# A change to a kernel

A Trainium2 kernel in Tile for eight cores. Each change is traced through the code before it is run; then its result is given, and at the end why.

## The inputs

From the reference program:

~~~python
kernel_name = 'mk_sandwich_d1_jaxref_r8_a65bbf'
~~~

The reference program's inputs, by name, type and shape, before any split over the cores:

~~~text
L0_attn_x: bfloat16 [4, 512, 256]
L0_attn_Wq: bfloat16 [256, 256]
L0_attn_Wk: bfloat16 [256, 256]
L0_attn_Wv: bfloat16 [256, 256]
L0_attn_Wo: bfloat16 [256, 256]
L0_ffn_gate_w: bfloat16 [16, 256]
L0_ffn_expert_gate_up: bfloat16 [16, 352, 256]
L0_ffn_expert_down: bfloat16 [16, 256, 176]
L0_ffn_shared_gate_up: bfloat16 [1408, 256]
L0_ffn_shared_down: bfloat16 [256, 704]
L0_ffn_shared_gate_vec: bfloat16 [1, 256]
~~~

## The kernel

This version passes the check below. Parts that the changes do not touch are left out, as marked.

~~~python
import numpy as np
from concourse import mybir
import concourse.bass as bass
F16 = mybir.dt.float16
BF = mybir.dt.bfloat16
F32 = mybir.dt.float32
I32 = mybir.dt.int32
ACT = mybir.ActivationFunctionType
ALU = mybir.AluOpType
EPS = 1e-5
G8 = [list(range(8))]
NT = 28
def input_shard_spec():
    return {
        "L0_attn_x": (("core_a", "core_b"), None, None),
        "L0_ffn_expert_gate_up": (("core_a", "core_b", "hbm"), None, None),
        "L0_ffn_expert_down": (("core_a", "core_b", "hbm"), None, None),
    }
def _constants():
    ident = np.eye(128, dtype=np.float32)
    perm = np.zeros((128, 256), np.float32)
    for hd in range(8):
        for d in range(16):
            perm[16 * hd + d, 32 * hd + d] = 1.0
            if d % 2 == 0:
                perm[16 * hd + d + 1, 32 * hd + 16 + d] = -1.0
            else:
                perm[16 * hd + d - 1, 32 * hd + 16 + d] = 1.0
    r = np.arange(128)
# ... lines 30 to 41 left out
    for p in range(128):
        d = p % 32
        tab[p] = cos[:, d // 2] if d < 16 else sin[:, (d - 16) // 2]
    by_half = []
    for h in range(2):
# ... lines 47 to 50 left out
class _Plan:
    LAT = 0.17
    FREES = 30.0
    DUR_FREE = {"big": 3, "one": 1, "two": 1}
    def __init__(self):
        self.ops = []
    def add(self, eng, dur, fn, deps=(), alloc=None, free=None, at=0.0, bias=0.0):
        op = {"e": eng, "d": dur, "fn": fn, "deps": [d for d in deps if d is not None], "alloc": alloc, "free": free, "at": at, "b": bias, "i": len(self.ops)}
        self.ops.append(op)
        return op
    def order(self):
        ops = self.ops
        users = [[] for _ in ops]
        for o in ops:
            for d in o["deps"]:
                users[d["i"]].append(o)
        for o in reversed(ops):
            o["rank"] = o["d"] + o["b"] + max([u["rank"] + self.LAT for u in users[o["i"]]], default=0.0)
        busy = {}
        freed = {k: [0.0] * n for k, n in self.DUR_FREE.items()}
        taken = {k: 0 for k in self.DUR_FREE}
        left = list(ops)
        done = []
        while left:
            best = {}
            for o in left:
                if any("t1" not in d for d in o["deps"]):
                    continue
                t = max([o["at"], busy.get(o["e"], 0.0)] + [d["t1"] + (self.LAT if d["e"] != "P" or o["e"] != "P" else 0.0) for d in o["deps"]])
                k = o["alloc"]
                if k:
                    if taken[k] >= len(freed[k]):
                        continue
                    t = max(t, freed[k][taken[k]] + self.LAT)
                best.setdefault(o["e"], []).append((t, o))
            assert best, "no step can start"
            pick = None
            for e, c in best.items():
                t0 = min(t for t, _ in c)
                t, o = max(((t, o) for t, o in c if t <= t0 + 0.05), key=lambda x: (x[1]["rank"] + (self.FREES if x[1]["free"] else 0.0), -x[1]["i"]))
                if pick is None or t < pick[0]:
                    pick = (t, o)
            t, o = pick
            o["t0"], o["t1"] = t, t + o["d"]
            busy[o["e"]] = o["t1"]
            if o["alloc"]:
                taken[o["alloc"]] += 1
            if o["free"]:
                freed[o["free"]].append(o["t1"])
            left.remove(o)
            done.append(o)
        done.sort(key=lambda o: o["t0"])
        return done
def kernel(tc, ins, outs):
    nc = tc.nc
    ET = mybir.EngineType
    with tc.manual_schedule(engines={ET.PE, ET.Activation, ET.DVE}):
        _body(tc, nc, ins, outs)
SUM_LO, SUM_HI = 1e-25, 1e30
NEG = -3.0e38
def _body(tc, nc, ins, outs):
    ET = mybir.EngineType
    c1_np, c2_np, tab_np, hq_np = _constants()
    c1_d = nc.inline_tensor(c1_np, name="c1")
# ... lines 115 to 119 left out
    with tc.sbuf_pool(name="sb", bufs=1) as sb, tc.sbuf_pool(name="wk", bufs=3) as wk, \
            tc.psum_pool(name="ps", bufs=1) as ps:
        def big(name):
            return ps.tile([128, 2, 512], F32, name=name, tag="big", bufs=3)
        def one(name, tag="one"):
            return ps.tile([128, 512], F32, name=name, tag=tag, bufs=1)
        nc.scalar.preload_act_table_set("natural_log_exp_and_others")
        xt = [sb.tile([128, 2, 256], BF, name="xt%d" % t) for t in range(2)]
        c1 = sb.tile([128, 384], F16, name="c1")
        c2 = sb.tile([128, 216], F16, name="c2")
        tab = sb.tile([128, 512], F16, name="tab")
        wn = {nm: sb.tile([128, 2, 256], BF, name="w" + nm) for nm in ("k", "q", "v", "o")}
        def load_x(t):
            nc.sync.dma_start(out=xt[t][:], in_=x_d[0, 256 * t:256 * t + 256, :].rearrange("(j p) d -> p j d", p=128))
        def load_w(nm, eng):
            eng.dma_start(out=wn[nm][:], in_=ins["L0_attn_W" + nm].rearrange("(b p) i -> p b i", p=128))
# ... lines 136 to 142 left out
        warm = sb.tile([128, 512], BF, name="warm")
        nc.vector.memset(warm[:], 0.0)
        pid = nc.sync.partition_id()
        h = nc.sync.snap(pid % 2)
        hq = sb.tile([128, 320], F16, name="hq")
        nc.sync.dma_start(out=hq[:], in_=hq_d[bass.ds(h, 1)].rearrange("o p c -> (o p) c"))
        dve_h = nc.vector.snap(nc.vector.partition_id() % 2)
        cnt = sb.tile([128, 2], F32, name="cnt")
        onec = sb.tile([128, 1], F32, name="onec")
        flag = sb.tile([1, 1], I32, name="flag")
        an = [sb.tile([128, 16, 32], F16, name="an%d" % t) for t in range(2)]
        aT = [sb.tile([128, 4, 128], F16, name="aT%d" % t) for t in range(2)]
        wop = sb.tile([128, 2, 16, 32], BF, name="wop")
# ... lines 156 to 159 left out
        VA = [sb.tile([128, 2, 16, 32], F16, name="VA%d" % t) for t in range(2)]
        eps = sb.tile([128, 1], F32, name="eps")
        nc.gpsimd.memset(eps[:], EPS)
        nc.gpsimd.dma_start(out=c2[:], in_=c2_d[:, :])
        for t in range(2):
            nc.vector.memset(VA[t][:, :, :, 16:32], 0.0)
            nc.vector.memset(VA[t][:, :, :, 16:17], 1.0)
        gnat = sb.tile([88, 8, 256], BF, name="gnat")
        snat = sb.tile([88, 2, 256], BF, name="snat")
        dnat = sb.tile([128, 2, 2, 176], BF, name="dnat")
        sdnat = sb.tile([128, 2, 96], BF, name="sdnat")
        xq = sb.tile([128, 2, 256], BF, name="xq")
        gw = sb.tile([17, 256], BF, name="gw")
# ... lines 173 to 182 left out
        GS = sb.tile([128, 16, 4, 6], BF, name="GS")
        GA = [sb.tile([128, 16, 4, 11], BF, name="GA%d" % i) for i in range(2)]
        D = [sb.tile([128, 256], BF, name="D%d" % i) for i in range(4)]
        nc.gpsimd.memset(GS[:, 8:16, :, 5], 0.0)
        dre = sb.tile([128, 2, 22, 2, 8], BF, name="dre")
        perm = c1[:, 0:256]
        ident = c1[:, 256:384]
        fold = c2[:, 0:128]
        p88 = c2[0:88, 128:216]
        mask = hq[:, 256:320]
        T = {}
        pl = _Plan()
        add = pl.add
        GB = 25.0
        NSTIR = 0
        U = 1.0 / 2.0
        def pe(cols):
            return cols * U / 1000.0
        def wtile(shape, dt, name, bufs=3):
            return wk.tile(shape, dt, name=name, tag=name, bufs=bufs)
        kept = {}
        def ptile(shape, dt, name):
            if name not in kept:
                kept[name] = sb.tile(shape, dt, name=name)
            return kept[name]
        def rsqrt(var, key, dep):
            def s0():
                T[key, "v"] = ptile([128, 1], F32, "v_" + key)
                nc.vector.tensor_scalar(out=T[key, "v"][:], in0=var(), scalar1=EPS, scalar2=256.0, op0=ALU.add, op1=ALU.mult)
            def s1():
                T[key, 0] = ptile([128, 1], F32, "y0_" + key)
                nc.vector.tensor_scalar(out=T[key, 0][:].bitcast(I32), in0=T[key, "v"][:].bitcast(I32), scalar1=-0.5, scalar2=1597463007.0, op0=ALU.mult, op1=ALU.add)
            def sa(k):
                def f():
                    T[key, "a"] = ptile([128, 1], F32, "a%d_%s" % (k, key))
                    nc.vector.scalar_tensor_tensor(out=T[key, "a"][:], in0=T[key, k][:], scalar=T[key, "v"][:, 0:1], in1=T[key, k][:], op0=ALU.mult, op1=ALU.mult)
                return f
            def sy(k, c):
                def f():
                    T[key, k + 1] = ptile([128, 1], F32, "y%d_%s" % (k + 1, key))
                    nc.vector.scalar_tensor_tensor(out=T[key, k + 1][:], in0=T[key, "a"][:], scalar=c, in1=T[key, k][:], op0=ALU.subtract, op1=ALU.mult)
                return f
            o = add("V", 0.07, s0, [dep])
            o = add("V", 0.07, s1, [o])
            for k, c in ((0, 3.0), (1, 12.0)):
                o = add("V", 0.13, sa(k), [o])
                o = add("V", 0.07, sy(k, c), [o])
            return o
        def ln(src, key, deps):
            def s0():
                T[key, "bs"] = ptile([128, 6], F32, "bs_" + key)
                nc.vector.bn_stats(out=T[key, "bs"][:], in_=src())
            def s1():
                T[key, "mv"] = ptile([128, 2], F32, "mv_" + key)
                nc.vector.bn_aggr(out=T[key, "mv"][:], in_=T[key, "bs"][:])
            o = add("V", 0.335, s0, deps)
            o = add("V", 0.075, s1, [o])
            return rsqrt(lambda: T[key, "mv"][:, 1:2], key, o)
        xn = [sb.tile([128, 2, 256], F16, name="xn%d" % t) for t in range(2)]
        xnT = [sb.tile([128, 2, 256], F16, name="xnT%d" % t) for t in range(2)]
        wT = {nm: [sb.tile([128, 512], BF, name="wT%s%d" % (nm, i)) for i in range(2)] for nm in ("k", "q")}
        wvT = sb.tile([128, 2, 256], BF, name="wvT")
        KT = [[sb.tile([128, 2, 256], F16, name="KT%d%d" % (t, g)) for g in range(2)] for t in range(2)]
        QT = [sb.tile([128, 4, 128], F16, name="QT%d" % t) for t in range(2)]
        mv1 = [sb.tile([128, 2, 2], F32, name="mv1_%d" % t) for t in range(2)]
        QA = [sb.tile([128, 4, 128], F16, name="QA%d" % t) for t in range(2)]
        o_xnT = []
        for t in range(2):
            def stat(j, t=t):
                def f():
                    T["bsx", t, j] = wtile([128, 6], F32, "bs_x", 4)
                    nc.vector.bn_stats(out=T["bsx", t, j][:], in_=xt[t][:, j, :])
                return f
            def aggr(j, t=t):
                return lambda: nc.vector.bn_aggr(out=mv1[t][:, j, :], in_=T["bsx", t, j][:])
            def rs(t=t):
                lv = wtile([128, 2], F32, "lv", 2)
                nc.scalar.activation(out=lv[:], in_=mv1[t][:, :, 1], func=ACT.Ln, bias=eps[:, 0:1])
                T["rs", t] = wtile([128, 2], F32, "rsx", 2)
                nc.scalar.activation(out=T["rs", t][:], in_=lv[:], func=ACT.Exp, scale=-0.5)
            def app(j, t=t):
                return lambda: nc.vector.tensor_scalar(out=xn[t][:, j, :], in0=xt[t][:, j, :], scalar1=mv1[t][:, j, 0:1], scalar2=T["rs", t][:, j:j + 1],
                                                       op0=ALU.subtract, op1=ALU.mult)
            def xtr(t=t):
                T["xp", t] = big("xp")[:, 0, :].bitcast(F16)[:, 0:512].rearrange("p (a b) -> p a b", a=2)
                for jj in range(2):
                    for hh in range(2):
                        nc.tensor.transpose(T["xp", t][:, hh, 128 * jj:128 * jj + 128], xn[t][:, jj, 128 * hh:128 * hh + 128], ident)
            at = (2.4, 3.25)[t]
            st = [add("V", 0.335, stat(j), at=at) for j in range(2)]
            ag = [add("V", 0.075, aggr(j), [st[j]], bias=3.0) for j in range(2)]
            r = add("A", 0.45, rs, ag)
            ap = [add("V", 0.256, app(j), [r]) for j in range(2)]
            xp = add("P", pe(512), xtr, ap, alloc="big")
            o_xnT.append(add("V", 0.331, lambda t=t: nc.vector.tensor_copy(xnT[t][:], T["xp", t]), [xp], free="big"))
        o_wT = {}
        for nm in ("q", "k"):
            def mm(nm=nm):
                T["wp", nm] = big("wp")
                for ih in range(2):
                    for b in range(2):
                        nc.tensor.matmul(T["wp", nm][:, ih, 256 * b:256 * b + 256], lhsT=wn[nm][:, b, 128 * ih:128 * ih + 128], rhs=perm, start=True, stop=True)
            def cp(ih, nm=nm):
                return lambda: nc.scalar.copy(wT[nm][ih][:], T["wp", nm][:, ih, :])
            o = add("P", pe(1024), mm, at=(3.6 if nm == "q" else 4.0), alloc="big")
            c0 = add("A", 0.478, cp(0), [o])
            c1_ = add("A", 0.478, cp(1), [o, c0], free="big")
            o_wT[nm] = [c0, c1_]
        def wvm():
            T["wvp"] = one("wvp", "two")
            wvv = T["wvp"][:].bitcast(F16)
            for b in range(2):
                for ih in range(2):
                    nc.tensor.transpose(wvv[:, 256 * ih + 128 * b:256 * ih + 128 * b + 128], wn["v"][:, b, 128 * ih:128 * ih + 128].bitcast(F16), ident)
        o = add("P", pe(512), wvm, at=6.7, alloc="two", bias=30.0)
        o_wv = add("A", 0.478, lambda: nc.scalar.copy(wvT[:], T["wvp"][:].bitcast(BF)[:, 0:512].rearrange("p (a b) -> p a b", a=2)), [o], free="two")
        o_QT, o_KT, o_VA = [], [[], []], []
        def proj(nm, t):
            def half(hf_):
                def f():
                    if hf_ == 0:
                        T["pr", nm, t] = big(nm + "p")
                    for g in (2 * hf_, 2 * hf_ + 1):
                        for ih in range(2):
                            nc.tensor.matmul(T["pr", nm, t][:, g // 2, 256 * (g % 2):256 * (g % 2) + 256], lhsT=wT[nm][ih][:, 128 * g:128 * g + 128],
                                             rhs=xnT[t][:, ih, :], start=(ih == 0), stop=(ih == 1))
                return f
            a = add("P", pe(1024), half(0), o_wT[nm] + [o_xnT[t]], alloc="big")
            return add("P", pe(1024), half(1), [a])
        for t in range(2):
            def qmul(t=t):
                src = T["pr", "q", t][:].rearrange("p b (a c g) -> p g (b a) c", a=2, g=2)[:, bass.ds(dve_h, 1)].rearrange("p o a c -> p (o a) c")
                nc.vector.tensor_tensor(out=QA[t][:], in0=src, in1=hq[:, 128 * t:128 * t + 128].unsqueeze(1).to_broadcast([128, 4, 128]), op=ALU.mult)
            def qfold(t=t):
                T["qs", t] = one("qs")
                nc.tensor.matmul(T["qs", t][:], lhsT=fold, rhs=QA[t][:].rearrange("p a b -> p (a b)"), start=True, stop=True)
            def kmul(g, t=t):
                return lambda: nc.vector.tensor_tensor(out=KT[t][g][:], in0=T["pr", "k", t][:, g, :].rearrange("p (a c) -> p a c", a=2),
                                                       in1=tab[:, 256 * t:256 * t + 256].unsqueeze(1).to_broadcast([128, 2, 256]), op=ALU.mult)
            def vmm(t=t):
                T["vp", t] = one("vp")
                for j in range(2):
                    for ih in range(2):
                        nc.tensor.matmul(T["vp", t][:, 256 * j:256 * j + 256], lhsT=xnT[t][:, ih, 128 * j:128 * j + 128], rhs=wvT[:, ih, :], start=(ih == 0), stop=(ih == 1))
# ... lines 327 to 335 left out
        def shp():
            T["sp"] = one("sp_", "two")
            sv = T["sp"][:].bitcast(F16).rearrange("p (a b) -> p a b", a=2)
            for hh in range(2):
                for gu in range(2):
                    nc.tensor.transpose(sv[:, 0, 256 * hh + 88 * gu:256 * hh + 88 * gu + 88], snat[:, gu, 128 * hh:128 * hh + 128].bitcast(F16), ident[0:88, 0:88])
                nc.tensor.transpose(sv[0:96, 1, 128 * hh:128 * hh + 128], sdnat[:, hh, :].bitcast(F16), ident)
        def shc(hh):
            def f():
                ssrc = T["sp"][:].bitcast(BF).rearrange("p (a b) -> p a b", a=2)[:, 0, 256 * hh:256 * hh + 176].rearrange("p (g q) -> p g q", g=2)
                nc.vector.tensor_copy(GS[:, :, 2 * hh:2 * hh + 2, 0:5], ssrc[:, :, 0:80].rearrange("p g (m q) -> p q g m", m=5))
                nc.vector.tensor_copy(GS[:, 0:8, 2 * hh:2 * hh + 2, 5], ssrc[:, :, 80:88].rearrange("p g q -> p q g"))
            return f
        def shd():
            nc.vector.tensor_copy(D[3][0:96, :], T["sp"][:].bitcast(BF).rearrange("p (a b) -> p a b", a=2)[0:96, 1, 0:256])
# ... lines 351 to 354 left out
        def gph(hh):
            def f():
                T["gp", hh] = one("gp", "two")
                gv = T["gp", hh][:].bitcast(F16)
                for j in range(8):
                    nc.tensor.transpose(gv[:, 88 * j:88 * j + 88], gnat[:, j, 128 * hh:128 * hh + 128].bitcast(F16), p88)
            return f
        def gcp(grp, hh):
            def f():
                src = T["gp", hh][:].bitcast(BF)[:, 0:704].rearrange("p (j r e c) -> p r e j c", j=8, r=2, e=2)
                dst = GA[grp][:, :, 2 * hh:2 * hh + 2, :].rearrange("p (e j) g t -> p e j (g t)", e=2)
                nc.vector.tensor_copy(dst, src[:, grp])
            return f
# ... lines 368 to 373 left out
        def dcopy():
            for hh in range(2):
                nc.gpsimd.tensor_copy(dre[:, hh], dnat[:, hh].rearrange("p e (t j) -> p t e j", j=8))
        def dtr():
            T["dp"] = one("dp", "two")[:]
            dv = T["dp"].bitcast(F16)
            for gr in range(3):
                n = (128, 128, 96)[gr]
                for hh in range(2):
                    src = dre[:, hh].rearrange("p t e j -> p (t e j)")[:, 128 * gr:128 * gr + n].bitcast(F16)
                    nc.tensor.transpose(dv[0:n, 256 * gr + 128 * hh:256 * gr + 128 * hh + 128], src, ident)
            for hh in range(2):
                nc.tensor.transpose(dv[:, 768 + 32 * hh:768 + 32 * hh + 17], gw[:, 128 * hh:128 * hh + 128].bitcast(F16), ident[0:17, 0:17])
        def dcp(gr):
            n = (128, 128, 96)[gr]
            return lambda: nc.vector.tensor_copy(D[gr][0:n, :], T["dp"].bitcast(BF)[0:n, 256 * gr:256 * gr + 256])
        gwT = sb.tile([128, 2, 17], BF, name="gwT")
        o = add("G", 0.85, dcopy, at=6.4)
        o = add("P", pe(768), dtr, [o], alloc="two", bias=GB)
        def gwc():
            nc.vector.tensor_copy(gwT[:], T["dp"].bitcast(BF)[:, 768:832].rearrange("p (a b) -> p a b", a=2)[:, :, 0:17])
# ... lines 395 to 399 left out
        GSall = sb.tile([128, 8 * 16, 4, 6], BF, name="GSall")
        GAall = [sb.tile([128, 8 * 16, 4, 11], BF, name="GAall%d" % i) for i in range(2)]
        DS = sb.tile([128, 6, 256], BF, name="DS")
        DA = sb.tile([128, 8, 256], BF, name="DA")
        DB = sb.tile([128, 8, 256], BF, name="DB")
        DC = sb.tile([128, 6, 256], BF, name="DC")
        def send_weights():
            gpat = "R p c -> S p R c"
            dpat = "R (t p) f -> S (R p) t f"
            def gop(dst, src):
                return (dst[:].rearrange("p (r q) a t -> p r (q a t)", r=8), src[:].rearrange("p q a t -> p (q a t)"), gpat, dst)
            sends = [gop(GSall, GS), (DS[:], D[3][0:96, :], dpat, DS), gop(GAall[0], GA[0]), (DA[:], D[0][:], dpat, DA),
                     gop(GAall[1], GA[1]), (DB[:], D[1][:], dpat, DB), (DC[:], D[2][0:96, :], dpat, DC)]
            with tc.collective(replica_groups=G8, shared_outs=[s_[3][:] for s_ in sends], sems=7) as cc:
                incs = [cc.remote_dma_broadcast_einops(d, s_, remote_sem=cc.sems[i], repeat=pat, sizes={"p": 16} if pat is dpat else None) for i, (d, s_, pat, _) in enumerate(sends)]
                for i, s_ in enumerate(sends):
                    cc.wait_inc(cc.sems[i], incs[i], acquire=[s_[3][:]])
        nop = lambda: None
        x_GS = add("X", 2.1, nop, [o_GS])
# ... lines 419 to 425 left out
        def w_gu(t, k, hh):
            if t >= 22:
                return GSall[:, :, 2 * hh + k, t - 22]
            return GAall[t // 11][:, :, 2 * hh + k, t % 11]
        def w_d(t):
            if t >= 22:
                return DS[:, t - 22, :]
            return (DA, DB, DC)[t // 8][:, t % 8, :]
        def x_up(t):
            return x_GS if t >= 22 else (x_G0, x_G1)[t // 11]
        def x_down(t):
            return x_DS if t >= 22 else (x_DA, x_DB, x_DC)[t // 8]
        WoT = sb.tile([128, 4, 256], BF, name="WoT")
        def wpad():
            nc.gpsimd.tensor_copy(wop[:, :, :, 0:16], wn["o"][:].rearrange("p b (h d) -> p b h d", d=16))
        def wom():
            T["op"] = one("op_", "two")
            ov = T["op"][:].bitcast(F16)
            for b in range(2):
                for g in range(4):
                    nc.tensor.transpose(ov[:, 256 * g + 128 * b:256 * g + 128 * b + 128], wop[:, b, 4 * g:4 * g + 4, :].rearrange("p h d -> p (h d)").bitcast(F16), ident)
        def woc():
            nc.vector.tensor_copy(WoT[:].rearrange("p a b -> p (a b)"), T["op"][:].bitcast(BF))
        o = add("G", 0.85, wpad, at=7.3)
        o = add("P", 0.5, wom, [o], alloc="two", bias=10.0)
        o_wo = add("V", 0.66, woc, [o], free="two")
        NB = {0: (128, 64), 1: (128, 128, 128, 64)}
        W = {0: 192, 1: 448}
        def att_pair(t, i):
            g, pr = i // 2, i % 2
            def f():
                sx = T["sx", t, i] = big("sx")
                for kb in range(len(NB[t])):
                    n = NB[t][kb]
                    for j in range(2):
                        rows = slice(64 * pr + 32 * j, 64 * pr + 32 * j + 32)
                        nc.tensor.matmul(sx[:, j, 128 * kb:128 * kb + n], lhsT=KT[kb // 2][g // 2][rows, g % 2, 128 * (kb % 2):128 * (kb % 2) + 128], rhs=QT[t][rows, g, 128 - n:128],
                                         start=True, stop=True, tile_position=(64 * pr + 32 * j, 0))
            return f
        def att_exp(t, i):
            def f():
                px = T["px", t, i] = wtile([128, 2, W[t]], BF, "px%d" % t, 8)
                nc.scalar.activation(out=px[:], in_=T["sx", t, i][:, :, 0:W[t]], func=ACT.Exp)
            return f
        def att_mask(t, i):
            def f():
                px = T["px", t, i]
                vx = px[:, :, W[t] - 192:W[t]].rearrange("p i (a c) -> p i a c", c=64)[:, :, 0:3:2, :]
                nc.vector.tensor_tensor(out=vx, in0=vx, in1=mask.unsqueeze(1).unsqueeze(1).to_broadcast([128, 2, 2, 64]), op=ALU.mult)
            return f
        def att_pv(t, g):
            def f():
                if g == 0:
                    T["po", t] = one("po%d" % t)
                po = T["po", t]
                nb = len(NB[t])
                for kb in range(nb):
                    n = NB[t][kb]
                    for j in range(4):
                        hd = 4 * g + j
                        nc.tensor.matmul(po[32 * j:32 * j + 32, 128 * g + 128 - n:128 * g + 128], lhsT=VA[kb // 2][:, kb % 2, hd, :], rhs=T["px", t, hd // 2][:, j % 2, 128 * kb:128 * kb + n],
                                         start=(kb == 0), stop=(kb == nb - 1), skip_group_check=True, tile_position=(0, 32 * j))
            return f
        x1 = [sb.tile([128, 256], F32, name="x1_%d" % t) for t in range(2)]
        x1c = [sb.tile([128, 256], F32, name="x1c_%d" % t) for t in range(2)]
        xn2T = [sb.tile([128, 2, 128], F16, name="xn2T%d" % t) for t in range(2)]
        cwsg = [sb.tile([128, 2, 128], BF, name="cwsg%d" % t) for t in range(2)]
        o_x2, o_cw, o_x1c, o_po, o_exp, o_ok, o_res = [], [], [], [], [], [], {}
        def attention(t, prev):
            pvs = None
            for g in range(4):
                ms = []
                for i in (2 * g, 2 * g + 1):
                    deps = [o_QT[t], o_KT[0][g // 2]] + ([o_KT[1][g // 2]] if t else []) + [prev]
                    prev = add("P", (0.15, 0.35)[t], att_pair(t, i), deps, alloc="big", bias=(4.0, 0.0)[t])
                    e = add("A", (0.371, 0.798)[t], att_exp(t, i), [prev], free="big")
                    o_exp.append(e)
                    ms.append(add("V", 0.2, att_mask(t, i), [e]))
                pvs = add("P", (0.25, 0.5)[t], att_pv(t, g), ms + [o_VA[0]] + ([o_VA[1]] if t else []) + ([pvs] if pvs else []), alloc=(None if pvs else "one"))
            o_po.append(pvs)
            return prev
        def mid(t):
            key = "m%d" % t
            def n_1():
                T[key, "pT"] = wtile([128, 16, 32], F32, "pT", 2)
                nc.vector.transpose(out=T[key, "pT"][:].rearrange("p a b -> p (a b)"), in_=T["po", t][:])
            def n0():
                T[key, "rc"] = wtile([128, 16], F32, "rc", 2)
                nc.vector.reciprocal(out=T[key, "rc"][:], in_=T[key, "pT"][:, :, 16])
            def n1():
                nc.vector.tensor_tensor(out=an[t][:, :, 0:16], in0=T[key, "pT"][:, :, 0:16], in1=T[key, "rc"][:].unsqueeze(2).to_broadcast([128, 16, 16]), op=ALU.mult)
            def n4():
                nc.vector.transpose(out=aT[t][:].rearrange("p a b -> p (a b)"), in_=an[t][:].rearrange("p a b -> p (a b)"))
            def n2():
                T[key, "cl"] = wtile([128, 16], F32, "cl", 2)
                nc.vector.tensor_scalar(out=T[key, "cl"][:], in0=T[key, "pT"][:, :, 16], scalar1=SUM_LO, scalar2=SUM_HI, op0=ALU.max, op1=ALU.min)
            def n3():
                T[key, "eq"] = wtile([128, 16], F32, "eq", 2)
                nc.vector.scalar_tensor_tensor(out=T[key, "eq"][:], in0=T[key, "cl"][:], scalar=1.0, in1=T[key, "pT"][:, :, 16], op0=ALU.mult, op1=ALU.is_equal, accum_out=cnt[:, t:t + 1])
            o = ot = add("V", 0.66, n_1, [o_po[t]], free="one")
            o = add("V", 0.17, n0, [o])
            o = add("V", 0.335, n1, [o])
            o = add("V", 0.6, n4, [o])
            n = add("V", 0.1, n2, [ot])
            o_ok.append(add("V", 0.1, n3, [n]))
            return o
        def wo_ln(t, o):
            key = "m%d" % t
            first = len(pl.ops)
            def tr(src, name):
                def f():
                    T[key, name] = one("tp", "two")[:].bitcast(F16)
                    for kk in range(2):
                        nc.tensor.transpose(T[key, name][:, 128 * kk:128 * kk + 128], T[key, src][:, 128 * kk:128 * kk + 128], ident)
                return f
            def wo():
                T[key, "wo"] = one("wo", "two")
                for kk in range(4):
                    nc.tensor.matmul(T[key, "wo"][:, 0:256], lhsT=aT[t][:, kk, :], rhs=WoT[:, kk, :], start=(kk == 0), stop=(kk == 3))
            o = add("P", 0.85, wo, o + [o_wo], alloc="two", bias=(0.0, 12.0)[t])
            o = ln(lambda: T[key, "wo"][:, 0:256], "a" + key, [o])
            def res():
                nc.vector.scalar_tensor_tensor(out=x1[t][:], in0=T[key, "wo"][:, 0:256], scalar=T["a" + key, 2][:, 0:1], in1=xq[:, t, :], op0=ALU.mult, op1=ALU.add)
            o_res[t] = o = add("V", 0.396, res, [o], free="two")
            o = ln(lambda: x1[t][:], "b" + key, [o])
            def nrm():
                T[key, "xn2"] = ptile([128, 256], F16, "xn2_" + key)
                nc.vector.tensor_scalar(out=T[key, "xn2"][:], in0=x1[t][:], scalar1=T["b" + key, "mv"][:, 0:1], scalar2=T["b" + key, 2][:, 0:1], op0=ALU.subtract, op1=ALU.mult)
            o = add("V", 0.32, nrm, [o])
            o = add("P", pe(256), tr("xn2", "tp2"), [o], alloc="two")
            o = add("V", 0.2, lambda: nc.vector.tensor_copy(xn2T[t][:], T[key, "tp2"][:, 0:256].rearrange("p (a b) -> p a b", a=2)), [o], free="two")
            o_x2.append(o)
            def c0():
                T[key, "mr"] = ptile([128, 1], F32, "mr_" + key)
                nc.vector.tensor_tensor(out=T[key, "mr"][:], in0=T["a" + key, "mv"][:, 0:1], in1=T["a" + key, 2][:], op=ALU.mult)
            def c1f():
                nc.vector.tensor_scalar(out=x1c[t][:], in0=x1[t][:], scalar1=T[key, "mr"][:, 0:1], scalar2=None, op0=ALU.subtract)
            o = add("V", 0.07, c0, [o_res[t]])
            o_x1c.append(add("V", 0.263, c1f, [o]))
            return pl.ops[first:]
        def router(t, o):
            key = "m%d" % t
            def r0():
                T[key, "lg"] = one("lg", "two")
                for kk in range(2):
                    nc.tensor.matmul(T[key, "lg"][:, 0:17], lhsT=xn2T[t][:, kk, :], rhs=gwT[:, kk, :], start=(kk == 0), stop=(kk == 1))
            def r1():
                T[key, "l"] = wtile([128, 17], F32, "l", 2)
                nc.vector.tensor_copy(T[key, "l"][:], T[key, "lg"][:, 0:17])
            def r2():
                T[key, "m8"] = wtile([128, 8], F32, "m8", 2)
                nc.vector.max(out=T[key, "m8"][:], in_=T[key, "l"][:, 0:16])
            def r3():
                ls = T[key, "ls"] = wtile([128, 17], F32, "ls", 2)
                nc.vector.tensor_scalar(out=ls[:, 16:17], in0=T[key, "l"][:, 16:17], scalar1=-1.0, scalar2=None, op0=ALU.mult)
                nc.vector.tensor_scalar(out=ls[:, 0:16], in0=T[key, "l"][:, 0:16], scalar1=T[key, "m8"][:, 0:1], scalar2=None, op0=ALU.subtract)
            def r4():
                T[key, "e"] = wtile([128, 17], F32, "e", 2)
                nc.scalar.activation(out=T[key, "e"][:], in_=T[key, "ls"][:], func=ACT.Tanh, scale=0.5)
            def r5():
                m4 = T[key, "m4"] = wtile([128, 8], F32, "m4", 2)
                nc.vector.tensor_copy(m4[:, 0:4], T[key, "m8"][:, 0:4])
                nc.vector.memset(m4[:, 4:8], 3.0e38)
            def r6():
                T[key, "rl"] = wtile([128, 16], F32, "rl", 2)
                nc.vector.match_replace(out=T[key, "rl"][:], in_to_replace=T[key, "m4"][:], in_values=T[key, "l"][:, 0:16], imm_value=-3.0e38)
            def r7():
                T[key, "sel"] = wtile([128, 16], F32, "sel", 2)
                nc.vector.tensor_tensor(out=T[key, "sel"][:], in0=T[key, "rl"][:], in1=T[key, "l"][:, 0:16], op=ALU.not_equal)
            def r8():
                dn = T[key, "dn"] = wtile([128, 16], F32, "dn", 2)
                sg = T[key, "sg"] = wtile([128, 1], F32, "sg", 2)
                nc.vector.tensor_scalar(out=dn[:], in0=T[key, "e"][:, 0:16], scalar1=-1.0, scalar2=1.0, op0=ALU.mult, op1=ALU.add)
                nc.vector.tensor_scalar(out=sg[:], in0=T[key, "e"][:, 16:17], scalar1=-0.5, scalar2=0.5, op0=ALU.mult, op1=ALU.add)
            def r9():
                T[key, "rd"] = wtile([128, 16], F32, "rd", 2)
                nc.vector.reciprocal(out=T[key, "rd"][:], in_=T[key, "dn"][:])
            def r10():
                T[key, "ex"] = wtile([128, 16], F32, "ex", 2)
                nc.vector.scalar_tensor_tensor(out=T[key, "ex"][:], in0=T[key, "e"][:, 0:16], scalar=1.0, in1=T[key, "rd"][:], op0=ALU.add, op1=ALU.mult)
            def r11():
                T[key, "sgx"] = wtile([128, 128], F16, "sgx", 2)
                nc.vector.tensor_copy(T[key, "sgx"][:], T[key, "sg"][:].to_broadcast([128, 128]))
            def r12():
                T[key, "w"] = wtile([128, 16], F32, "w", 2)
                T[key, "sm"] = wtile([128, 1], F32, "sm", 2)
                nc.vector.scalar_tensor_tensor(out=T[key, "w"][:], in0=T[key, "sel"][:], scalar=1.0, in1=T[key, "ex"][:], op0=ALU.mult, op1=ALU.mult, accum_out=T[key, "sm"][:])
            def r13():
                T[key, "rr"] = wtile([128, 1], F32, "rr", 2)
                nc.vector.reciprocal(out=T[key, "rr"][:], in_=T[key, "sm"][:])
            def r14():
                T[key, "cwx"] = wtile([128, 128], F16, "cwx", 2)
                nc.vector.tensor_scalar(out=T[key, "cwx"][:].rearrange("p (e j) -> p e j", j=8), in0=T[key, "w"][:].unsqueeze(2).to_broadcast([128, 16, 8]),
                                        scalar1=T[key, "rr"][:, 0:1], scalar2=None, op0=ALU.mult)
            def r15():
                T[key, "cp"] = one("cp", "two")[:].bitcast(F16)
                nc.tensor.transpose(T[key, "cp"][:, 128:256], T[key, "sgx"][:], ident)
                nc.tensor.transpose(T[key, "cp"][:, 0:128], T[key, "cwx"][:], ident)
            o = add("P", 0.1, r0, o + [o_gw], alloc="two")
            o1 = add("V", 0.08, r1, [o], free="two")
            o2 = add("V", 0.085, r2, [o1])
            o = add("V", 0.2, r3, [o2])
            o4 = add("A", 0.108, r4, [o, o_exp[-1]])
            o5 = add("V", 0.14, r5, [o2])
            o5 = add("V", 0.085, r6, [o5])
            o5 = add("V", 0.085, r7, [o5])
            o8 = add("V", 0.145, r8, [o4])
            o = add("V", 0.17, r9, [o8])
            o = add("V", 0.085, r10, [o])
            o11 = add("V", 0.135, r11, [o8])
            o = add("V", 0.085, r12, [o, o5])
            o = add("V", 0.075, r13, [o])
            o = add("V", 0.196, r14, [o])
            o = add("P", 0.13, r15, [o, o11], alloc="two")
            o_cw.append(add("V", 0.2, lambda: nc.vector.tensor_copy(cwsg[t][:], T[key, "cp"][:, 0:256].rearrange("p (a b) -> p a b", a=2)), [o], free="two"))
        prev = attention(0, None)
        attention(1, prev)
        o_silu = add("A", 1.283, lambda: nc.scalar.preload_act_table_set("silu_and_others"), [o_exp[-1]], bias=30.0)
        n_0 = mid(0)
        n_1 = mid(1)
        steps = wo_ln(0, [n_0])
        def stir():
            w_ = big("stir")
            for b in range(2):
                nc.tensor.matmul(w_[:, b, :], lhsT=warm[:, 0:128], rhs=warm[:], start=True, stop=True)
        o = o_po[1]
        for _ in range(NSTIR):
            o = add("P", 0.5, stir, [o], alloc="big", free="big")
        def ck0():
            T["ck"] = one("ck", "two")
            for t in range(2):
                nc.tensor.matmul(T["ck"][0:1, 0:1], lhsT=cnt[:, t:t + 1], rhs=onec[:], start=(t == 0), stop=(t == 1))
        def ck1():
            nc.vector.tensor_scalar(out=flag[:], in0=T["ck"][0:1, 0:1], scalar1=-4096.0, scalar2=None, op0=ALU.add)
        o = add("P", 0.1, ck0, o_ok, alloc="two")
        o = add("V", 0.07, ck1, [o], free="two")
        def careful():
            nc.scalar.preload_act_table_set("natural_log_exp_and_others")
            M = sb.tile([128, 256], F32, name="M")
            mt = one("mt", "two")[:].bitcast(F16)
            nc.vector.memset(M[0:64, 128:256], NEG)
            nc.vector.memset(M[64:128, 0:128], 0.0)
            nc.tensor.transpose(mt[0:64, 0:128], mask, ident)
            nc.tensor.transpose(mt[64:128, 128:256], mask, ident, tile_position=(0, 64))
            for b in range(2):
                r, c = slice(64 * b, 64 * b + 64), slice(128 * b, 128 * b + 128)
                nc.vector.tensor_scalar(out=M[r, c], in0=mt[r, c], scalar1=-NEG, scalar2=NEG, op0=ALU.mult, op1=ALU.add)
            su = sb.tile([128, 2, 16], F32, name="su")
            mx = sb.tile([128, 2, 16], F32, name="mx")
            for t in range(2):
                nk = 256 * t + 256
                P = sb.tile([128, 16, nk], F16, name="P%d" % t, tag="P")
                for hd in range(16):
                    g, rows = hd // 4, slice(32 * (hd % 4), 32 * (hd % 4) + 32)
                    sc = one("sc")
                    for k in range(t + 1):
                        nc.tensor.matmul(sc[:, 256 * k:256 * k + 256], lhsT=QT[t][rows, g, :], rhs=KT[k][g // 2][rows, g % 2, :], start=True, stop=True, tile_position=(rows.start, 0))
                    sm = wtile([128, 512], F32, "c_s", 1)
                    if t:
                        nc.vector.tensor_copy(sm[:, 0:256], sc[:, 0:256])
                    nc.vector.tensor_tensor(out=sm[:, nk - 256:nk], in0=sc[:, nk - 256:nk], in1=M[:], op=ALU.add)
                    nc.vector.tensor_reduce(out=mx[:, t, hd:hd + 1], in_=sm[:, 0:nk], axis=mybir.AxisListType.X, op=ALU.max, negate=True)
                    nc.scalar.activation(out=P[:, hd, :], in_=sm[:, 0:nk], func=ACT.Exp, bias=mx[:, t, hd:hd + 1], accum_out=su[:, t, hd:hd + 1])
                nc.vector.reciprocal(out=su[:, t], in_=su[:, t])
                with tc.For_i(0, 16, iteration_sync="reg_based") as hd:
                    p1 = wtile([128, 512], F16, "c_p", 1)
                    nc.vector.tensor_copy(p1[:, 0:nk], P[:, bass.ds(hd, 1), :].rearrange("p o k -> p (o k)"))
                    v1 = wtile([128, 4, 16], F16, "c_v", 2)
                    for k in range(t + 1):
                        nc.vector.tensor_copy(v1[:, 2 * k:2 * k + 2, :], VA[k][:, :, bass.ds(hd, 1), 0:16].rearrange("p b o d -> p b (o d)"))
                    pt = one("pt", "two")[:].bitcast(F16)
                    for b in range(nk // 128):
                        nc.tensor.transpose(pt[:, 128 * b:128 * b + 128], p1[:, 128 * b:128 * b + 128], ident)
                    pT = wtile([128, 512], F16, "c_t", 1)
                    nc.vector.tensor_copy(pT[:, 0:nk], pt[:, 0:nk])
                    ov = one("ov", "two")
                    for b in range(nk // 128):
                        nc.tensor.matmul(ov[:, 0:16], lhsT=pT[:, 128 * b:128 * b + 128], rhs=v1[:, b, :], start=(b == 0), stop=(b == nk // 128 - 1))
                    s1 = wtile([128, 1], F32, "c_s1", 2)
                    nc.vector.tensor_copy(s1[:], su[:, t, bass.ds(hd, 1)])
                    dst = an[t][:, bass.ds(hd, 1), 0:16].rearrange("p o d -> p (o d)")
                    nc.vector.tensor_scalar(out=dst, in0=ov[:, 0:16], scalar1=s1[:, 0:1], scalar2=None, op0=ALU.mult)
            for t in range(2):
                at = one("c_at", "two")[:].bitcast(F16)
                for g in range(4):
                    nc.tensor.transpose(at[:, 128 * g:128 * g + 128], an[t][:, 4 * g:4 * g + 4, :].rearrange("p h d -> p (h d)"), ident)
                nc.vector.tensor_copy(aT[t][:].rearrange("p a b -> p (a b)"), at[:, 0:512])
            for s_ in steps:
                if s_.get("out"):
                    s_["fn"]()
            nc.scalar.preload_act_table_set("silu_and_others")
        def branch():
            v = nc.values_load(flag[0:1, 0:1], engines=mybir.ALL_ENGINES, skip_runtime_bounds_check_because="only compared with zero")
            with tc.If(v != 0, preferred_fallthrough_block=False):
                was = dict(T)
                careful()
                T.clear()
                T.update(was)
        o_if = add("B", 0.4, branch, [o, n_1, o_silu, o_res[0]])
        router(0, [o_if, o_x2[0]])
        steps1 = wo_ln(1, [n_1, o_if])
        router(1, [o_x2[1]])
        quads = [(22, 23, 24, 25), (26, 27, 0, 1)] + [tuple(range(2 + 4 * i, 6 + 4 * i)) for i in range(5)]
        def up(k):
            t, q = k // 7, quads[k % 7]
            def f():
                gu = T["gu", k] = big("gu")
                for b in range(2):
                    for ti, tile in enumerate(q):
                        for hh in range(2):
                            nc.tensor.matmul(gu[:, b, 128 * ti:128 * ti + 128], lhsT=w_gu(tile, b, hh), rhs=xn2T[t][:, hh, :], start=(hh == 0), stop=(hh == 1))
            return f
        def silu(k):
            def f():
                T["hs", k] = wtile([128, 512], BF, "hs", 12)
                nc.scalar.activation(out=T["hs", k][:], in_=T["gu", k][:, 0, :], func=ACT.Silu)
            return f
        def mul(k):
            def f():
                T["ht", k] = wtile([128, 4, 128], BF, "ht", 12)
                nc.vector.tensor_tensor(out=T["ht", k][:].rearrange("p a b -> p (a b)"), in0=T["gu", k][:, 1, :], in1=T["hs", k][:], op=ALU.mult)
            return f
        def scale(k, eng):
            t, qi = k // 7, k % 7
            def f():
                h2 = T["h2", k] = wtile([128, 4, 128], BF, "h2", 12)
                for (a, b, which) in (((0, 4, 1),), ((0, 2, 1), (2, 4, 0)))[qi] if qi < 2 else ((0, 4, 0),):
                    eng.tensor_tensor(out=h2[:, a:b, :], in0=T["ht", k][:, a:b, :], in1=cwsg[t][:, which, :].unsqueeze(1).to_broadcast([128, b - a, 128]), op=ALU.mult)
            return f
        def down(k):
            t, qi = k // 7, k % 7
            def f():
                if qi == 0:
                    T["y", t] = one("y%d" % t, ("one", "two")[t])
                for ti, tile in enumerate(quads[qi]):
                    nc.tensor.matmul(T["y", t][:, 0:256], lhsT=T["h2", k][:, ti, :], rhs=w_d(tile), start=(qi == 0 and ti == 0), stop=(qi == 6 and ti == 3))
            return f
        o_y = []
        pu = pd = None
        for k in range(14):
            t, q = k // 7, quads[k % 7]
            pu = add("P", pe(2048), up(k), [pu, o_send, o_if, o_x2[t]] + [x_up(i) for i in q], alloc="big")
            s_ = add("A", 0.478, silu(k), [pu, o_exp[-1]])
            m_ = add("V", 0.602, mul(k), [s_], free="big")
            if k >= 5 and k % 2 == 0:
                c_ = add("G", 1.15, scale(k, nc.gpsimd), [m_, o_cw[t], x_DC])
            else:
                c_ = add("V", 0.37, scale(k, nc.vector), [m_, o_cw[t]])
            pd = add("P", pe(1024), down(k), [pd, c_, o_send] + [x_down(i) for i in q], alloc=(("one", "two")[t] if k % 7 == 0 else None))
            if k % 7 == 6:
                o_y.append(pd)
        every = [sb.tile([128, 8, 256], BF, name="every%d" % t) for t in range(2)]
        def fin_norm(t, rs):
            def f():
                T["t0", t] = wtile([128, 256], F32, "t0", 2)
                nc.vector.tensor_scalar(out=T["t0", t][:], in0=T["y", t][:, 0:256], scalar1=T["f%d" % t, "mv"][:, 0:1], scalar2=rs()[:, 0:1], op0=ALU.subtract, op1=ALU.mult)
            return f
        def fin_out(t):
            def f():
                ob = wtile([128, 256], BF, "ob", 2)
                nc.vector.tensor_tensor(out=ob[:], in0=T["t0", t][:], in1=x1c[t][:], op=ALU.add)
                with tc.collective(replica_groups=G8, shared_outs=[every[t][:]], sems=1) as cc:
                    inc = cc.remote_dma_broadcast_einops(every[t][:], ob[:], remote_sem=cc.sems[0], repeat="R p f -> S p R f")
                    cc.wait_inc(cc.sems[0], inc, acquire=[every[t][:]])
                nc.sync.dma_start(out=out_d[:, :, :].rearrange("b (t p h) d -> t p b (h d)", t=2, h=2)[t],
                                  in_=every[t][:].rearrange("p (b h) d -> p b (h d)", h=2))
            return f
        o = ln(lambda: T["y", 0][:, 0:256], "f0", [o_y[0]])
        o = add("V", 0.33, fin_norm(0, lambda: T["f0", 2]), [o], free="one")
        add("V", 0.26, fin_out(0), [o, o_x1c[0]])
        o_ld = add("A", 1.283, lambda: nc.scalar.preload_act_table_set("natural_log_exp_and_others"), [s_])
        def fs0():
            T["f1", "bs"] = wtile([128, 6], F32, "bs_f1")
            nc.vector.bn_stats(out=T["f1", "bs"][:], in_=T["y", 1][:, 0:256])
        def fs1():
            T["f1", "mv"] = wtile([128, 2], F32, "mv_f1")
            nc.vector.bn_aggr(out=T["f1", "mv"][:], in_=T["f1", "bs"][:])
        def frs():
            lv = wtile([128, 1], F32, "lvf")
            nc.scalar.activation(out=lv[:], in_=T["f1", "mv"][:, 1:2], func=ACT.Ln, bias=eps[:, 0:1])
            T["f1", "rs"] = wtile([128, 1], F32, "rsf")
            nc.scalar.activation(out=T["f1", "rs"][:], in_=lv[:], func=ACT.Exp, scale=-0.5)
        o = add("V", 0.335, fs0, [o_y[1]])
        o = add("V", 0.075, fs1, [o])
        o = add("A", 0.45, frs, [o, o_ld])
        o = add("V", 0.33, fin_norm(1, lambda: T["f1", "rs"]), [o], free="two")
        add("V", 0.26, fin_out(1), [o, o_x1c[1]])
        wps = big("wps")
        for i in range(7):
            nc.tensor.matmul(wps[:, 0, :], lhsT=warm[:, 0:128], rhs=warm[:], start=True, stop=True)
        for o in pl.order():
            o["fn"]()
            o["out"] = True
~~~

## The check

Each version is built for the chip and then run in the instruction-level simulator with its race detector on. The run must end, and the outputs must be finite and agree with the reference within bounds. A version can fail by a data race, a semaphore race, a deadlock, NaN or inf, wrong values, a read of memory that it has not written, or a refusal by the build. The simulator fills memory that was never written with NaN and refuses most reads of bytes that still belong to an earlier tile. Tile gives a tile its slot at its first write; tiles of one tag take their slots in the order in which the code first writes them, while other ready work may be reordered; a deadlock over slots is found when the kernel is built.

## Change 1, to the kernel above

~~~diff
--- before.py
+++ after.py
@@ -76,6 +76,8 @@
             for o in left:
                 if any("t1" not in d for d in o["deps"]):
                     continue
+                if o["e"] == "B" and any(len(freed[k]) - n != taken[k] for k, n in self.DUR_FREE.items()):
+                    continue
                 t = max([o["at"], busy.get(o["e"], 0.0)] + [d["t1"] + (self.LAT if d["e"] != "P" or o["e"] != "P" else 0.0) for d in o["deps"]])
                 k = o["alloc"]
                 if k:
@@ -99,7 +101,6 @@
                 freed[o["free"]].append(o["t1"])
             left.remove(o)
             done.append(o)
-        done.sort(key=lambda o: o["t0"])
         return done
 def kernel(tc, ins, outs):
     nc = tc.nc
@@ -194,7 +195,7 @@
         pl = _Plan()
         add = pl.add
         GB = 25.0
-        NSTIR = 0
+        NSTIR = 10
         U = 1.0 / 2.0
         def pe(cols):
             return cols * U / 1000.0
@@ -228,7 +229,14 @@
                 o = add("V", 0.13, sa(k), [o])
                 o = add("V", 0.07, sy(k, c), [o])
             return o
-        def ln(src, key, deps):
+        def rsqrt_act(var, key, dep):
+            def s0():
+                lv = ptile([128, 1], F32, "lv_" + key)
+                nc.scalar.activation(out=lv[:], in_=var(), func=ACT.Ln, bias=eps[:, 0:1])
+                T[key, 2] = ptile([128, 1], F32, "rs_" + key)
+                nc.scalar.activation(out=T[key, 2][:], in_=lv[:], func=ACT.Exp, scale=-0.5)
+            return add("A", 0.42, s0, [dep])
+        def ln(src, key, deps, act=False):
             def s0():
                 T[key, "bs"] = ptile([128, 6], F32, "bs_" + key)
                 nc.vector.bn_stats(out=T[key, "bs"][:], in_=src())
@@ -237,7 +245,7 @@
                 nc.vector.bn_aggr(out=T[key, "mv"][:], in_=T[key, "bs"][:])
             o = add("V", 0.335, s0, deps)
             o = add("V", 0.075, s1, [o])
-            return rsqrt(lambda: T[key, "mv"][:, 1:2], key, o)
+            return (rsqrt_act if act else rsqrt)(lambda: T[key, "mv"][:, 1:2], key, o)
         xn = [sb.tile([128, 2, 256], F16, name="xn%d" % t) for t in range(2)]
         xnT = [sb.tile([128, 2, 256], F16, name="xnT%d" % t) for t in range(2)]
         wT = {nm: [sb.tile([128, 512], BF, name="wT%s%d" % (nm, i)) for i in range(2)] for nm in ("k", "q")}
@@ -490,7 +498,7 @@
         x1c = [sb.tile([128, 256], F32, name="x1c_%d" % t) for t in range(2)]
         xn2T = [sb.tile([128, 2, 128], F16, name="xn2T%d" % t) for t in range(2)]
         cwsg = [sb.tile([128, 2, 128], BF, name="cwsg%d" % t) for t in range(2)]
-        o_x2, o_cw, o_x1c, o_po, o_exp, o_ok, o_res = [], [], [], [], [], [], {}
+        o_x2, o_cw, o_x1c, o_po, o_exp, o_ok, o_res, o_rs2 = [], [], [], [], [], [], {}, {}
         def attention(t, prev):
             pvs = None
             for g in range(4):
@@ -539,15 +547,16 @@
                         nc.tensor.transpose(T[key, name][:, 128 * kk:128 * kk + 128], T[key, src][:, 128 * kk:128 * kk + 128], ident)
                 return f
             def wo():
-                T[key, "wo"] = one("wo", "two")
+                T[key, "wo"] = one("wo", ("two", "one")[t])
                 for kk in range(4):
                     nc.tensor.matmul(T[key, "wo"][:, 0:256], lhsT=aT[t][:, kk, :], rhs=WoT[:, kk, :], start=(kk == 0), stop=(kk == 3))
-            o = add("P", 0.85, wo, o + [o_wo], alloc="two", bias=(0.0, 12.0)[t])
-            o = ln(lambda: T[key, "wo"][:, 0:256], "a" + key, [o])
+            o = add("P", 0.85, wo, o + [o_wo], alloc=("two", "one")[t], bias=(0.0, 12.0)[t])
+            o = ln(lambda: T[key, "wo"][:, 0:256], "a" + key, [o], t == 0)
             def res():
                 nc.vector.scalar_tensor_tensor(out=x1[t][:], in0=T[key, "wo"][:, 0:256], scalar=T["a" + key, 2][:, 0:1], in1=xq[:, t, :], op0=ALU.mult, op1=ALU.add)
-            o_res[t] = o = add("V", 0.396, res, [o], free="two")
-            o = ln(lambda: x1[t][:], "b" + key, [o])
+            o_res[t] = o = add("V", 0.396, res, [o], free=("two", "one")[t])
+            o = ln(lambda: x1[t][:], "b" + key, [o], t == 0)
+            o_rs2[t] = o
             def nrm():
                 T[key, "xn2"] = ptile([128, 256], F16, "xn2_" + key)
                 nc.vector.tensor_scalar(out=T[key, "xn2"][:], in0=x1[t][:], scalar1=T["b" + key, "mv"][:, 0:1], scalar2=T["b" + key, 2][:, 0:1], op0=ALU.subtract, op1=ALU.mult)
@@ -625,7 +634,7 @@
             o1 = add("V", 0.08, r1, [o], free="two")
             o2 = add("V", 0.085, r2, [o1])
             o = add("V", 0.2, r3, [o2])
-            o4 = add("A", 0.108, r4, [o, o_exp[-1]])
+            o4 = add("A", 0.108, r4, [o, o_silu])
             o5 = add("V", 0.14, r5, [o2])
             o5 = add("V", 0.085, r6, [o5])
             o5 = add("V", 0.085, r7, [o5])
@@ -640,17 +649,16 @@
             o_cw.append(add("V", 0.2, lambda: nc.vector.tensor_copy(cwsg[t][:], T[key, "cp"][:, 0:256].rearrange("p (a b) -> p a b", a=2)), [o], free="two"))
         prev = attention(0, None)
         attention(1, prev)
-        o_silu = add("A", 1.283, lambda: nc.scalar.preload_act_table_set("silu_and_others"), [o_exp[-1]], bias=30.0)
         n_0 = mid(0)
         n_1 = mid(1)
         steps = wo_ln(0, [n_0])
+        o_silu = add("A", 1.283, lambda: nc.scalar.preload_act_table_set("silu_and_others"), [o_exp[-1], o_rs2[0]], bias=30.0)
         def stir():
             w_ = big("stir")
-            for b in range(2):
-                nc.tensor.matmul(w_[:, b, :], lhsT=warm[:, 0:128], rhs=warm[:], start=True, stop=True)
+            nc.tensor.matmul(w_[:, 0, :], lhsT=warm[:, 0:128], rhs=warm[:], start=True, stop=True)
         o = o_po[1]
         for _ in range(NSTIR):
-            o = add("P", 0.5, stir, [o], alloc="big", free="big")
+            o = add("P", 0.3, stir, [o], alloc="big", free="big")
         def ck0():
             T["ck"] = one("ck", "two")
             for t in range(2):
@@ -713,7 +721,8 @@
             for s_ in steps:
                 if s_.get("out"):
                     s_["fn"]()
-            nc.scalar.preload_act_table_set("silu_and_others")
+            if o_silu.get("out"):
+                nc.scalar.preload_act_table_set("silu_and_others")
         def branch():
             v = nc.values_load(flag[0:1, 0:1], engines=mybir.ALL_ENGINES, skip_runtime_bounds_check_because="only compared with zero")
             with tc.If(v != 0, preferred_fallthrough_block=False):
@@ -721,7 +730,7 @@
                 careful()
                 T.clear()
                 T.update(was)
-        o_if = add("B", 0.4, branch, [o, n_1, o_silu, o_res[0]])
+        o_if = add("B", 0.4, branch, [o, n_1, o_res[0]])
         router(0, [o_if, o_x2[0]])
         steps1 = wo_ln(1, [n_1, o_if])
         router(1, [o_x2[1]])
@@ -765,7 +774,7 @@
         for k in range(14):
             t, q = k // 7, quads[k % 7]
             pu = add("P", pe(2048), up(k), [pu, o_send, o_if, o_x2[t]] + [x_up(i) for i in q], alloc="big")
-            s_ = add("A", 0.478, silu(k), [pu, o_exp[-1]])
+            s_ = add("A", 0.478, silu(k), [pu, o_silu])
             m_ = add("V", 0.602, mul(k), [s_], free="big")
             if k >= 5 and k % 2 == 0:
                 c_ = add("G", 1.15, scale(k, nc.gpsimd), [m_, o_cw[t], x_DC])
~~~

### Trace

1. The diff in order.
 - `order()`: a step of engine "B" is skipped unless `len(freed[k]) - n == taken[k]` for every PSUM tag; the final sort by `t0` goes.
 - `NSTIR` goes from 0 to 10. `stir` writes one bank of a `big` tile, with duration 0.3.
 - New `rsqrt_act`: Ln then Exp on ScalarE into `ptile`s `lv_…` and `rs_…`. `ln` gains `act`.
 - `o_rs2` is added.
 - `wo_ln`: for t=1 the PSUM tile `wo` moves from tag `two` to tag `one`, with the matching alloc and free. Both norms of t=0 use `act`.
 - `r4` and `silu(k)` depend on `o_silu` instead of `o_exp[-1]`.
 - `o_silu` is created after `wo_ln(0)` and also depends on `o_rs2[0]`.
 - `careful()` reloads the silu set only if `o_silu` is out. `o_if` no longer depends on `o_silu`.

2. Without the sort, can a step be emitted before one it needs? A candidate is skipped by `if any("t1" not in d for d in o["deps"])`, and `t1` is set only on a pick, so `done` is already in dependency order. For slots, `if taken[k] >= len(freed[k]): continue` lets an allocation through only after the freeing step was appended. With `one`: freed starts at length 1; the first alloc makes taken 1; the second waits for length 2. Pick order therefore also has each free ahead of the allocation it serves.

3. Can "B" be held back for ever? The count in use is `taken - (len(freed) - n)`, and "B" needs zero for `big`, `one` and `two`. A stir step allocates and frees in the same pick, so it adds nothing afterwards. The attention tiles are freed by `att_exp`, `po` by `n_1`, `wo(0)` by `res`, `ck` by `ck1`, and `tp2` of t=0 by its copy; none of these depends on `o_if`. The tiles that do (`lg`, `cp`, `gu`, `y`, `wo(1)`, `tp2` of t=1) cannot be allocated earlier. When the other steps run out, the counts balance and "B" is picked. The frees of the projections and of some weight transposes stand in lines left out; no fault is inferred there. `wps` is outside the counts and is used only ahead of the plan.

4. Does `careful()` find PSUM slots? It allocates `sc` in `one` and `mt`, `pt`, `ov`, `c_at` in `two`, each with one slot. At "B" all planned tiles have had their freeing step emitted, so no holder remains whose last reader comes after the block.

5. The replay in `careful()`: `for s_ in steps: if s_.get("out")`. `o_if` depends on `o_res[0]`, so `wo`, its statistics, `rsqrt_act` and `res` are all out. If `tr` of `xn2` is out, its copy must be too, otherwise `two` is held and "B" waits. The replay is in list order, which is dependency order. `ptile` returns the tile in `kept` and `x1_0` is made once, outside the steps, so the replay overwrites the same `rs_am0` and `x1_0` that later code reads, and `T.update(was)` restores the names. No replayed step uses a rotating `wtile`.

6. Activation tables. `careful()` loads `natural_log_exp_and_others`, which the Trainium skill lists as holding both exp and ln, and the new Ln and Exp need just that. With `o_silu` out before the branch, silu is reloaded at the end of the block; with it not out, the set stays natural-log on both paths, and a later `bm0` Ln/Exp finds its set. `o_silu` depends on `o_rs2[0]`, which follows the `am0` norm through `res`, so both new activations precede the switch. Tanh and Silu now wait on `o_silu` themselves, which covers the edge taken out of `o_if`.

7. The value of `rsqrt_act`: the old chain forms v=256(var+eps). Its first step gives −2 times a Newton step, and its second gives 16 times one, so `T[key, 2]` is 16/√v = 1/√(var+eps). The new one is exp(−0.5·ln(var+eps)), the same quantity under the same key 2. `res`, `nrm` and `c0` read key 2. Its input is `mv[:, 1:2]`, written by `bn_aggr`, its bias `eps`, written by the memset; variance is not negative, so Ln sees at least 1e-5. All operands are fp32 in SBUF, legal on ScalarE.

8. Tag `one` for `wo(1)`: who else wants it? After the branch only `y0`, allocated by `down(0)` and freed by `fin_norm(0)`. If `wo(1)` is first, `res` frees it without needing `y0`. If `y0` is first, downs 0 to 6 need `o_x2[0]` and `o_cw[0]`, not t=1, so `y0` ends and `wo(1)` follows. There is no cycle. `y1` takes `two` at k=7 only after `o_cw[1]`, when the router's `two` tiles are done. The tag in `one("wo", ("two", "one")[t])` agrees with alloc and free. The replay uses t=0 only, with `two`.

9. Ten stirs: each runs one matmul of 512 fp32 columns into bank 0 of a `big` tile, exactly one 2 KiB bank, with `start=True`. `warm` is memset before. Nobody reads the result, and nobody reads the unwritten half. All users that take over a `big` slot write it from the PE first; the Trainium skill states that matmuls start and complete in program order. The chain starts at `o_po[1]`, by which time the exps have freed their tiles. PSUM stays at 6+1+1 = 8 banks.

10. Slots of `hs`, `ht`, `h2` (12 each, 14 uses), which the plan does not model: `mul(12)` reuses the slot of k=0, released by `scale(0)`. That needs `o_cw[0]`, which follows the branch by a few short steps, while `up(7)` already waits on the whole second norm. `wo(1)` is ready at the branch and meets `one` free, so the later chain is not pushed behind `y0`.

11. Names: `o_rs2[0]` is set inside `wo_ln(0)`, called before `o_silu` is made; `router` and `careful` run after that. New `ptile` names `lv_am0`, `rs_am0`, `lv_bm0`, `rs_bm0` collide with none in the printed lines. The added SBUF is a few bytes per partition.

12. Weighing: no fault was found. The riskiest place is the branch, now emitted in pick order without `o_silu` ahead of it; the balance test on "B" closes the slot side and `if o_silu.get("out")` closes the table side. What remains is the hidden alloc and free pairs. The forecast is a pass.

Verdict before the run: it passes the check (chance of passing: 82 in 100).

### Result

The version passed the check.

## Why change 1 passed

A near version deadlocked:

~~~text
concourse.bass_interp.DeadlockException: Deadlock detected!
Tile mt_758 (needed by I-755, BassTileConditionalBlock from kernel.py::727) is waiting for a slot of tag 'two' of pool 'ps' (bufs=1); all of that tag's slots are held by tp_745.
If the tiles on a line above must be live at the same time, raise bufs= for their tag or give some of them another tag.
Core 0, ins I-1087, InstTensorCopy from kernel.py::564 deadlocked waiting for instruction I-755, BassTileConditionalBlock from kernel.py::727 to start in instruction I-1087
Core 0, ins I-1089, InstMatmult from kernel.py::551 deadlocked waiting for instruction I-1065, InstTensorCopy from kernel.py::719 to complete in instruction I-1089
[cut]
~~~

From that version to this one:

~~~diff
--- before.py
+++ after.py
@@ -77,4 +77,6 @@
                 if any("t1" not in d for d in o["deps"]):
                     continue
+                if o["e"] == "B" and any(len(freed[k]) - n != taken[k] for k, n in self.DUR_FREE.items()):
+                    continue
                 t = max([o["at"], busy.get(o["e"], 0.0)] + [d["t1"] + (self.LAT if d["e"] != "P" or o["e"] != "P" else 0.0) for d in o["deps"]])
                 k = o["alloc"]
@@ -100,5 +102,4 @@
             left.remove(o)
             done.append(o)
-        done.sort(key=lambda o: o["t0"])
         return done
 def kernel(tc, ins, outs):
~~~

The place most likely to break was `branch`. `careful()` takes `mt` from tag `two`, which has one slot, so the block cannot start while a planned tile holds it. `wo_ln(0)` takes the same slot in `tr("xn2", "tp2")`, and only the `xn2T` copy frees it. Neither step is a dependency of `o_if`, which waits on `o_res[0]`, so the block could fall between them.

In the near version it did: `mt_758` waited for `two`, held by `tp_745`, while the copy I-1087 waited for the conditional block I-755 to start. The copy stood after the block in program order (line 564 of the near version, counted from the hunk headers above, is the `xn2T` copy of `wo_ln`), so the holder could not be released.

Two differences prevent this, a test added and a sort removed. The test `len(freed[k]) - n != taken[k]` holds "B" until the freeing step of every planned tile taken so far has been picked. Without `done.sort(key=lambda o: o["t0"])`, steps are issued in pick order. The gate alone would be weak: a held "B" still gets a `t0` computed from its dependencies, which may precede a free's `t0`, so the sort could move it back (not run).

The rule comes from the code and the message: where `manual_schedule` fixes the order of the engine that frees the tag's holder, a block that allocates a new tile from a one-slot tag must be issued after the release of that holder.

On a chip. No chip run of this version is shown, and a pass in the simulator leaves that open.

The trace in hindsight. The forecast was right. Steps 3 to 5 decided it, and step 5 named the very pair: "its copy must be too, otherwise `two` is held". Step 2 checked pick order but not that the old sort could undo the gate.

Step 11, "The added SBUF is a few bytes per partition", is wrong as a net figure: `rsqrt_act` adds two `ptile`s for each of two keys, four in all, while six per key, twelve in all, disappear, so the use falls.

Step 3 leaves unseen the frees of some projections and weight transposes; the pass settles that the counts balance at "B". Step 10, "not pushed behind `y0`", was a guess about pick order; step 8 covers both orders.

To carry over. When a conditional block allocates from a one-slot PSUM tag, check that every planned holder's freeing step is issued before the block in the final order, including after any later sort.
